# A change to a kernel

A Trainium2 kernel in raw Bass. Each change is traced through the code before it is run; then its result is given, and at the end why.

## The inputs

From the reference program:

~~~python
kernel_name = 'mk_hybrid_d1_jaxref_r8_f18a81'
~~~

The reference program's inputs, by name, type and shape:

~~~text
L0_attn_a_hidden_states: float32 [1, 2048, 256]
L0_attn_a_Wq_idx: float32 [256, 256]
L0_attn_a_bq_idx: float32 [256]
L0_attn_a_Wk_idx: float32 [256, 256]
L0_attn_a_bk_idx: float32 [256]
L0_attn_a_idx_w: float32 [4]
L0_attn_a_w_ctrl: float32 [256]
L0_attn_a_b_ctrl: float32 []
L0_attn_a_Wq: float32 [256, 3072]
L0_attn_a_W_dkv: float32 [256, 128]
L0_attn_a_kv_norm_w: float32 [64]
L0_attn_a_W_ukv: float32 [64, 4096]
L0_attn_a_Wo: float32 [2048, 256]
L0_attn_b_w_dkv: float32 [128, 256]
L0_attn_b_w_q: float32 [256, 256]
L0_attn_b_w_uk: float32 [256, 128]
L0_attn_b_w_uv: float32 [256, 128]
L0_attn_b_w_o: float32 [256, 256]
L0_ffn_gate_w: float32 [256, 8]
L0_ffn_w1: float32 [8, 256, 224]
L0_ffn_w2: float32 [8, 224, 256]
L0_ffn_w3: float32 [8, 256, 224]
L0_ffn_sw1: float32 [256, 224]
L0_ffn_sw2: float32 [224, 256]
L0_ffn_sw3: float32 [256, 224]
L0_ffn_expert_bias: float32 [8]
~~~

## The kernel

This version passes the check below. Parts that the changes do not touch are left out, as marked.

~~~python
from contextlib import ExitStack
import concourse.bass as bass
from concourse import mybir
F32 = mybir.dt.float32
F32R = mybir.dt.float32r
BF16 = mybir.dt.bfloat16
U32 = mybir.dt.uint32
I32 = mybir.dt.int32
ALU = mybir.AluOpType
ACT = mybir.ActivationFunctionType
AX = mybir.AxisListType
P = 128
S = 2048
D = 256
NT = S // P
KC = D // P
CH = 512
NCH = S // CH
LN_EPS = 1e-5
NEG = -1.0e9
HA, DN, DR, DV, RANK = 16, 128, 64, 128, 64
# ... lines 22 to 24 left out
GH = 4
LAG, FLIP_AT, SCORES_BY, Y_AT, PROJECT_AT = 3, 0.4, 0.75, (0.1, 0.3), 1 + 3e-6
SCALE_A = 1.0 / float(DN + DR) ** 0.5
HB = 16
DHB = D // HB
SLOPE = 0.0625
KVB = 128
SCALE_B = float(DHB) ** -0.5
R_LO, R_HI2, R_ALIBI, R_MAX = 16, 32, 48, 49
HIDE = -1.0e30
E, HID, TOPK = 8, 224, 2
EE = E + 1
HH = HID // 2
SLOTS = TOPK * S // P + E
# ... lines 39 to 50 left out
        self.eng, self.sem, self.n = eng, sem, 0
# ... lines 52 to 60 left out
    def sb(self, name, shape, dt=F32):
        return self.enter_context(self.nc.sbuf_tensor(f"{self.tag}_{name}", shape, dt))
    def sem(self, name):
        self.used.append(self.enter_context(self.nc.semaphore(f"{self.tag}_{name}")))
        return self.used[-1]
# ... lines 66 to 73 left out
def layernorm(nc, tag, x, xT, bank, ident, mean, rstd):
    DEEP = 4
    with Phase(nc, tag) as phase:
        sb, sem = phase.sb, phase.sem
# ... lines 78 to 81 left out
        xn = [sb(f"xn{p}", [P, D]) for p in range(DEEP)]
# ... lines 83 to 89 left out
        with nc.Block() as block:
            @block.vector
            def _(dve):
                with dve.Fori(0, NT // DEEP) as i:
                    for p in range(DEEP):
                        at = bass.ds(i * DEEP + p, 1)
# ... lines 96 to 112 left out
                with dve.Fori(0, NT // DEEP) as i:
                    for p in range(DEEP):
                        t = i * DEEP + p
# ... lines 116 to 119 left out
            def _(act):
                act.wait_ge(var_ready, 1)
                nc.scalar.activation(std[:], var[:], ACT.Sqrt).then_inc(std_ready, 1)
                act.sem_inc(stored, DEEP)
                with act.Fori(0, NT // DEEP) as i:
                    for p in range(DEEP):
                        t = i * DEEP + p
                        act.wait_ge(turned, t + 1 + DEEP)
                        nc.scalar.activation(xT[:, :, bass.ds(t * P, P)],
# ... lines 129 to 131 left out
            def _(pe):
                pe.sem_inc(turned, DEEP)
                with pe.Fori(0, NT // DEEP) as i:
                    for p in range(DEEP):
                        t = i * DEEP + p
                        pe.wait_ge(xn_ready, t + 1)
                        pe.wait_ge(stored, t + 1)
                        for c in range(KC):
                            last = nc.tensor.transpose(bank[p][:, c * P:(c + 1) * P], xn[p][:, c * P:(c + 1) * P],
                                                       ident[:])
                        last.then_inc(turned, 1)
def index_mask(nc, arg, x, xT, bank, const, bias, empty, filled, sent):
    with Phase(nc, "ix") as phase:
        sb, sem = phase.sb, phase.sem
# ... lines 146 to 156 left out
        with Phase(nc, "ixp") as inner:
# ... lines 158 to 163 left out
            zeros = sbi("zeros", [P, SLOTS // 4, D])
# ... lines 165 to 179 left out
            with nc.Block() as block:
                @block.sync
                def _(sp):
# ... lines 183 to 195 left out
                    for n in range(4):
                        sp.dma_start(sent[n * SLOTS // 4 * P:(n + 1) * SLOTS // 4 * P, :].rearrange("(n p) d -> p n d", p=P),
# ... lines 198 to 204 left out
                def _(pe):
                    pe.wait_ge(loaded, LOADS * 16)
                    for n in range(HI * NCH):
# ... lines 208 to 210 left out
                        for k in range(KC):
                            last = nc.tensor.matmul(bank[n % 4][:], w_k[:, k, h, :, :].rearrange("p a d -> p (a d)"),
                                                    xT[:, k, c * CH:(c + 1) * CH], start=k == 0, stop=k == KC - 1)
# ... lines 214 to 230 left out
                def _(dve):
# ... lines 232 to 236 left out
                    nc.vector.tensor_reduce(pooled[:], xT[:], AX.X, ALU.add).then_inc(pooled_ready, 1)
# ... lines 238 to 278 left out
        for g in range(NT // GT):
            index_scores(nc, f"ixs{g}", g, xT, bank, w_q, b_q, q_stack, k_stack, k_lo, qs, relu, weight, scores, high, low)
            index_threshold(nc, f"ixt{g}", g, bank, const, scores, kth, masked, junk_act, row, flag, aim, shift,
                            places, best, pick, bad_row, unsolved, top, bias, empty, filled)
def index_scores(nc, tag, g, xT, bank, w_q, b_q, q_stack, k_stack, k_lo, qs, relu, weight, scores, high, low):
    with Phase(nc, tag) as phase:
        sem = phase.sem
# ... lines 286 to 297 left out
        with nc.Block() as block:
            @block.gpsimd
            def _(pool):
                pool.wait_ge(low_done, HI * QC)
                def stage(t, p):
                    pool.wait_ge(dotted, (t + 1) * NCH * HI)
                    nc.gpsimd.tensor_copy(qs[p][:], q_stack[:, :, slice(t * P, t * P + P) if isinstance(t, int) else
                                                            bass.ds(t * P, P)].bitcast(F32)).then_inc(staged, 1)
# ... lines 306 to 314 left out
                for t in range(2):
                    stage(t, t)
                with pool.Fori(0, GT // 2 - 1) as i:
                    for p in range(2):
                        join(i * 2 + p)
                        stage(i * 2 + p + 2, p)
# ... lines 321 to 323 left out
            def _(pe):
                pe.sem_inc(dotted, NCH * HI * 2)
                for n in range(HI * QC):
                    h, c = divmod(n, QC)
                    for k in range(KC):
                        last = nc.tensor.matmul(bank[n][:], w_q[:, k, h, :, :].rearrange("p a d -> p (a d)"),
                                                xT[:, k, g * GT * P + c * CH:g * GT * P + (c + 1) * CH],
# ... lines 331 to 391 left out
def index_threshold(nc, tag, g, bank, const, scores, kth, masked, junk_act, row, flag, aim, shift, places, best, pick,
# ... lines 393 to 395 left out
    with Phase(nc, tag) as phase:
        sem = phase.sem
# ... lines 398 to 405 left out
        with nc.Block() as block:
# ... lines 407 to 425 left out
            def _(pe):
                pe.wait_ge(bad_ready, 1)
                nc.tensor.matmul(bank[7][:, 0:1], const["mean"][:], bad_row[:], start=True, stop=True).then_inc(summed, 1)
            @block.vector
            def _(dve):
# ... lines 431 to 582 left out
                for j in range(GT):
                    t = g * GT + j
                    diag = bias[:, TRI[t + 1] - P:TRI[t + 1]]
                    step(tensor(diag, diag, const["causal"][:], ALU.min))
# ... lines 587 to 594 left out
def prepare_a(nc, arg, x, xT, bank, const, k_hi, k_lo, c_stack, w_all, w_out, nowhere, rope, xT_rows):
    with Phase(nc, "pa") as phase:
        sb, sem = phase.sb, phase.sem
# ... lines 598 to 631 left out
        with nc.Block() as block:
            @block.sync
            def _(sp):
# ... lines 635 to 649 left out
                sp.dma_start(xT_rows, xT[:]).then_inc(x_in, 16)
# ... lines 651 to 653 left out
            def _(pe):
                pe.wait_ge(dkv_in, 16)
                for t in range(NT):
                    for k in range(KC):
                        last = nc.tensor.matmul(bank[t // 4][:, t % 4 * P:(t % 4 + 1) * P], xT[:, k, t * P:(t + 1) * P],
# ... lines 659 to 676 left out
                for t in range(NT):
                    last = nc.tensor.transpose(bank[t // 4][:, t % 4 * P:(t % 4 + 1) * P], keys[:, t, :], const["ident"][:])
# ... lines 679 to 681 left out
                for t in range(NT):
                    last = nc.tensor.matmul(bank[4][0:RANK, 0:P], keys[:, t, 0:RANK], const["mean"][:],
# ... lines 684 to 686 left out
                for h in range(HA):
                    last = nc.tensor.matmul(bank[5][:, 0:D], mean_c[:], w_out[0:RANK, h, :], start=h == 0, stop=h == HA - 1)
                last.then_inc(mean_done, 1)
            @block.scalar
            def _(act):
# ... lines 692 to 704 left out
                for n in range(HA // 2):
                    act.wait_ge(absorbed, 4 + n + 1)
                    nc.scalar.activation(w_out[:, 2 * n:2 * n + 2, :], bank[4 + n % 4].rearrange("p (a n) -> p a n", a=2),
# ... lines 708 to 751 left out
def attention_a(nc, arg, x, xT, bank, const, k_hi, k_lo, c_stack, bias, empty, filled, w_all, w_out, nowhere, rope, xT_rows):
# ... lines 753 to 757 left out
    RING = 4
    with Phase(nc, "aa") as phase:
        sb, sem = phase.sb, phase.sem
# ... lines 761 to 765 left out
        prob = [[sb(f"prob0{h}", [P, S - P])[:] for h in range(GH)],
                [xT[:, h, :] for h in range(KC)] + [sb(f"prob1{h}", [P, S])[:] for h in range(KC, GH)]]
# ... lines 768 to 773 left out
        inv = [sb(f"inv{p}", [P, GH]) for p in range(2)]
# ... lines 775 to 796 left out
        score_bank, turn_bank, out_bank = bank[0:2], bank[2:2 + RING], bank[6]
        y_bank = q_bank = bank[7]
        def plan(t, left, scored, flipped, queried):
            todo = []
            for j in range(t + 1):
                todo.append((j / (t + 1), ("turn", j)))
                todo.append(((j + LAG) / (t + 1) + 2e-6, ("weigh", j)))
            if left:
                todo += [(Y_AT[pair], ("y", pair)) for pair in range(GH // 2)]
            if scored:
                n = GH * chunks[(t + 1) % NT]
                for k in range(n):
                    todo.append(((k + 0.5) / n * SCORES_BY, ("score", *divmod(k, chunks[(t + 1) % NT]))))
            if flipped:
                todo.append((FLIP_AT, ("flip",)))
            if queried:
                todo.append((PROJECT_AT, ("project",)))
            return [what for _, what in sorted(todo, key=lambda one: one[0])]
# ... lines 815 to 828 left out
        with nc.Block() as block:
# ... lines 830 to 857 left out
            def _(pe):
# ... lines 859 to 869 left out
                def flip(i, t):
# ... lines 871 to 873 left out
                    for h in range(GH):
                        last = nc.tensor.transpose(q_bank[:, h * P:(h + 1) * P], q_nat[:, h, :], const["ident"][:])
# ... lines 876 to 888 left out
                def turn(i, t, j):
# ... lines 890 to 893 left out
                    for h in range(GH):
                        last = nc.tensor.transpose(turn_bank[(TB[t] + j) % RING][:, h * P:(h + 1) * P],
                                                   prob[t % 2][h][:, j * P:(j + 1) * P], const["ident"][:])
                    last.then_inc(turned, 1)
                def weigh(i, t, j):
                    g, n = i * NT + t, i * TN + TB[t] + j
                    out, ring = out_bank, (TB[t] + j) % RING
# ... lines 901 to 907 left out
                def leave(i, t, pair):
# ... lines 909 to 913 left out
                    for h in range(2 * pair, 2 * pair + 2):
                        head = i * GH + h
                        last = nc.tensor.matmul(y_bank[:, h % 2 * D:(h % 2 + 1) * D], out_t[:, h * P:(h + 1) * P],
                                                w_out[:, head if isinstance(head, int) else bass.ds(head, 1), :],
# ... lines 918 to 950 left out
            def _(act):
# ... lines 952 to 970 left out
                def split_turned(i, t, j):
# ... lines 972 to 974 left out
                    nc.scalar.activation(pt_hi[(TB[t] + j) % RING][:], turn_bank[(TB[t] + j) % RING], ACT.Copy).then_inc(pt_hi_done, 1)
                def keep(i, t):
# ... lines 977 to 979 left out
                    nc.scalar.activation(out_t[:], out_bank, ACT.Copy).then_inc(kept, 1)
# ... lines 981 to 1002 left out
            def _(dve):
# ... lines 1004 to 1022 left out
                def split_turned(i, t, j):
# ... lines 1024 to 1026 left out
                    nc.vector.tensor_tensor(pt_lo[ring][:], turn_bank[(TB[t] + j) % RING], pt_hi[ring][:].bitcast(F32),
                                            ALU.subtract).then_inc(pt_lo_done, 1)
                def invert(i, t):
# ... lines 1030 to 1032 left out
                    nc.vector.reciprocal(inv[t % 2][:], total[t % 2][:]).then_inc(total_turned, 1)
                    dve.wait_ge(total_turned, g + 1)
                    nc.vector.tensor_scalar(inv[t % 2][:], inv[t % 2][:], filled[:, t:t + 1], None,
                                            ALU.mult).then_inc(inv_done, 1)
                def add(i, t, pair):
# ... lines 1038 to 1040 left out
                    for h in range(2 * pair, 2 * pair + 2):
                        dve.wait_ge(x_added, g * GH + h + 4 * GH)
                        nc.vector.scalar_tensor_tensor(out=x[:, t, :], in0=y_bank[:, h % 2 * D:(h % 2 + 1) * D],
                                                       scalar=inv[t % 2][:, h:h + 1], in1=x[:, t, :],
# ... lines 1045 to 1074 left out
def prepare_b(nc, arg, xT, bank, stash, values):
    with Phase(nc, "pb") as phase:
        sb, sem = phase.sb, phase.sem
# ... lines 1078 to 1089 left out
        RING = 4
        FIRST_Q, FIRST_K, FIRST_V, ALL = NCH, NCH + KC * NCH, NCH + 2 * KC * NCH, NCH + 2 * KC * NCH + NT // 2
        with nc.Block() as block:
# ... lines 1093 to 1098 left out
                for n in range(2 * KC):
                    name, m = "qk"[n // KC], n % KC
                    sp.wait_ge(lo_done, NCH * (n + 1))
                    for which in ("_hi", "_lo"):
                        sp.dma_start(stash[name + which][m * P:(m + 1) * P, :], part[name + which][:, m, :].bitcast(F32)).then_inc(stashed, 16)
                sp.wait_ge(stashed, 2 * 2 * KC * 16)
            @block.gpsimd
            def _(pool):
                nc.gpsimd.memset(values[:, :, :, DHB:], 1.0).then_inc(ones_done, 1)
            @block.tensor
            def _(pe):
                pe.wait_ge(loaded, 4 * 16)
                for n in range(ALL):
                    if n >= RING:
                        pe.wait_ge(stored, n - RING + 1)
                    if FIRST_Q <= n - RING < FIRST_V:
                        pe.wait_ge(lo_done, n - RING - FIRST_Q + 1)
                    out = bank[n % RING]
                    if n < FIRST_Q:
                        for k in range(KC):
                            last = nc.tensor.matmul(out[:], w_dkv[:, k, :], xT[:, k, n * CH:(n + 1) * CH],
                                                    start=k == 0, stop=k == KC - 1)
                    elif n < FIRST_K:
                        m, c = divmod(n - FIRST_Q, NCH)
                        for k in range(KC):
                            last = nc.tensor.matmul(out[:], w_q[:, k, m * P:(m + 1) * P], xT[:, k, c * CH:(c + 1) * CH],
                                                    start=k == 0, stop=k == KC - 1)
                    elif n < FIRST_V:
                        m, c = divmod(n - FIRST_K, NCH)
                        pe.wait_ge(stored, NCH)
                        last = nc.tensor.matmul(out[:], w_uk[:, m * P:(m + 1) * P], c_kv[:, c * CH:(c + 1) * CH],
                                                start=True, stop=True)
                    else:
                        for j in range(2):
                            t = 2 * (n - FIRST_V) + j
                            last = nc.tensor.matmul(out[:, j * D:(j + 1) * D], c_kv[:, t * P:(t + 1) * P], w_uv[:],
                                                    start=True, stop=True)
                    last.then_inc(done, 1)
            @block.scalar
            def _(act):
                for n in range(ALL):
                    act.wait_ge(done, n + 1)
                    have = bank[n % RING][:]
                    if n < FIRST_Q:
                        into, scale = c_kv[:, n * CH:(n + 1) * CH], 1.0
                    elif n < FIRST_V:
                        m, c = divmod((n - FIRST_Q) % (KC * NCH), NCH)
                        name, scale = ("q_hi", SCALE_B) if n < FIRST_K else ("k_hi", 1.0)
                        into = part[name][:, m, c * CH:(c + 1) * CH]
                    else:
                        t = 2 * (n - FIRST_V)
                        into, scale = values[:, :, t:t + 2, 0:DHB].rearrange("p h t d -> p t h d"), 1.0
                        have = have.rearrange("p (t h d) -> p t h d", t=2, d=DHB)
                    nc.scalar.activation(into, have, ACT.Copy, scale=scale).then_inc(stored, 1)
            @block.vector
            def _(dve):
                for n in range(FIRST_Q, FIRST_V):
                    m, c = divmod((n - FIRST_Q) % (KC * NCH), NCH)
                    name, scale = ("q", SCALE_B) if n < FIRST_K else ("k", 1.0)
                    dve.wait_ge(stored, n + 1)
                    cols = slice(c * CH, (c + 1) * CH)
                    nc.vector.scalar_tensor_tensor(out=part[name + "_lo"][:, m, cols], in0=bank[n % RING][:], scalar=scale,
                                                   in1=part[name + "_hi"][:, m, cols].bitcast(F32),
# ... lines 1162 to 1167 stand in the diff
        k_stack = [sb(f"k_stack{p}", [P, S], F32R) for p in range(NB)]
        after_wide = sb("after_wide", [P, 2, P])
        after = sb("after", [P, 2, P], BF16)
        ident16 = sb("ident16", [P, P], BF16)
        same = xT
        w_out = sb("w_out", [P, KC, D])
        part_max = [sb(f"part_max{p}", [P, 2, NT]) for p in range(2)]
        row_max = [sb(f"row_max{p}", [P, NT]) for p in range(2)]
        neg_max = [sb(f"neg_max{p}", [NT, P], F32R) for p in range(2)]
        prob = [sb(f"prob{n}", [P, CH]) for n in range(4)]
# ... lines 1178 to 1188 stand in the diff
        s_ready = sem("s_ready")
        s_used = sem("s_used")
        max_ready = sem("max_ready")
        max_out = sem("max_out")
        max_in = sem("max_in")
        t_ready = sem("t_ready")
        t_taken = sem("t_taken")
        pv_done = sem("pv_done")
        kept = sem("kept")
        act_go = sem("act_go")
        buffers_set = sem("buffers_set")
        inv_done = sem("inv_done")
        o_done = sem("o_done")
        o_turned = sem("o_turned")
        o_t_done = sem("o_t_done")
# ... lines 1204 to 1209 stand in the diff
                   for c in range(NCH) for kb in range(4 * (c + 1))]
        NSU, NTU = len(S_UNITS), len(T_UNITS)
        AHEAD = 6
        ENDS = [sum(4 * (k + 1) for k in range(c + 1)) for c in range(NCH)]
        SLOTS = NTU + 1 + NCH
        def order(h):
            todo = [n % NSU for n in range(AHEAD, AHEAD + NSU) if h + 1 + n // NSU < HB]
            columns = sum(S_UNITS[n][2] for n in todo)
            steps, sent, turn_at = [], 0, None
# ... lines 1219 to 1225 stand in the diff
                    if one == NSU - 1:
                        turn_at = n + 3
                if n == turn_at:
                    steps.append(("turn",))
                if n >= 2:
                    steps.append(("weigh", n - 2))
                if n - 4 in ENDS[:-1]:
                    steps.append(("flip", ENDS.index(n - 4)))
            if turn_at is not None and turn_at >= NTU + 2:
                steps.append(("turn",))
            return steps + [("s", n) for n in todo] + [("flip", NCH - 1)]
        def slots(steps):
            return {what: n for n, what in enumerate(w for w in steps if w[0] in ("t", "turn", "flip"))}
        USUAL = order(0)
        TURN = slots(USUAL)[("turn",)]
# ... lines 1241 to 1249 stand in the diff
                                               (k_stack, 0, "k_hi"), (k_stack, R_LO, "k_hi"), (k_stack, R_HI2, "k_lo")):
                        sp.dma_start(stack[b][first:first + DHB, :].bitcast(F32), stash[name][rows, :]).then_inc(staged[b], 16)
                    sp.dma_start(v_stack[b][:], values[:, h if isinstance(h, int) else bass.ds(h, 1), :, :]).then_inc(staged[b], 16)
                def send_max(h, slot, b):
                    sp.wait_ge(t_taken, slot + 1 + 2)
                    sp.dma_start(max_rows, neg_max[b % 2][:].bitcast(F32)).then_inc(max_out, 16)
                    sp.wait_ge(max_out, h * 16 + 16)
# ... lines 1257 to 1269 stand in the diff
                with sp.Fori(0, HB // NB - 1) as i:
                    for b in range(NB):
                        h = i * NB + b
                        send_max(h + 1, h * SLOTS + 1 + TURN, (b + 1) % NB)
                        sp.wait_ge(pv_done, (h + 1) * NTU + 4)
                        stage(h + NB, b)
                for h in range(HB - NB, HB - 1):
                    send_max(h + 1, h * SLOTS + 1 + slots(order(h))[("turn",)], (h + 1) % NB)
            @block.tensor
            def _(pe):
                pe.sem_inc(pv_done, 4)
                def s_piece(h, b, n, turn):
                    t, k0, w = S_UNITS[n]
                    if n == 0:
                        pe.wait_ge(staged[b], turn * 7 * 16 + 7 * 16)
                    pe.wait_ge(s_used, h * NSU + n + 1)
                    for c in range(0, w, CH):
                        cw = min(CH, w - c)
                        diag = k0 + c + cw == (t + 1) * P
                        if diag:
                            nc.tensor.matmul(s_bank[n % 2][:, c + cw - P:c + cw], ident16[:], after[:, 0, :],
                                             start=True, stop=False, skip_group_check=True)
                        last = nc.tensor.matmul(s_bank[n % 2][:, c:c + cw], q_stack[b][0:R_MAX, t * P:(t + 1) * P],
                                                k_stack[b][0:R_MAX, k0 + c:k0 + c + cw], start=not diag, stop=True,
                                                skip_group_check=True)
                    last.then_inc(s_ready, 1)
                def turn_max(h, b, slot, bank_of):
                    pe.wait_ge(max_ready, h + 1)
                    pe.wait_ge(t_taken, slot + 1)
                    nc.tensor.transpose(bank_of[0:NT, 0:P], row_max[b % 2][:], const["ident"][:]).then_inc(t_ready, 1)
                def t_piece(h, b, n, slot, bank_of):
                    c, kb, q0, w = T_UNITS[n]
                    if n == 0:
                        pe.wait_ge(max_in, h * 16 + 16)
                    pe.wait_ge(t_taken, slot + 1)
                    diag = kb >= 4 * c
                    if diag:
                        nc.tensor.matmul(bank_of[:, 0:P], ident16[:], after[:, 1, :], start=True, stop=False,
                                         skip_group_check=True)
                    last = nc.tensor.matmul(bank_of[:, 0:w], k_stack[b][0:R_MAX + 1, kb * P:(kb + 1) * P],
                                            q_stack[b][0:R_MAX + 1, q0:q0 + w], start=not diag, stop=True,
                                            skip_group_check=True)
                    last.then_inc(t_ready, 1)
                def weigh(h, b, n, slot):
                    c, kb, q0, w = T_UNITS[n]
                    pe.wait_ge(t_taken, slot + 1 + 2)
                    if kb == 0:
                        pe.wait_ge(kept, h * NCH + c + 1)
                    at = q0 - c * CH
                    parts = [(0, P, True), (P, w, False)] if kb >= 4 * c else [(0, w, False)]
                    for first, end, stop in parts:
                        if first < end:
                            last = nc.tensor.matmul(o_bank[c % 2][0:DHB + 1, at + first:at + end], v_stack[b][:, kb, :],
                                                    prob[n % 4][:, first:end], start=kb == 0 and first == 0, stop=stop,
                                                    skip_group_check=True)
                    last.then_inc(pv_done, 1)
                def flip(h, c, slot, bank_of):
                    pe.wait_ge(kept, h * NCH + c + 3)
                    pe.wait_ge(t_taken, slot + 1)
                    for j in range(CH // P):
                        last = nc.tensor.transpose(bank_of[:, j * P:(j + 1) * P], o_rows[c % 2][:, j * P:(j + 1) * P],
                                                   const["ident"][:])
                    last.then_inc(t_ready, 1)
                def step(h, b, turn, steps):
                    place = slots(steps)
                    later = 1
                    for what in steps:
                        slot = h * SLOTS + 1 + place.get(what, 0)
                        if what[0] == "s":
                            if what[1] == 0:
                                later = 2
                            s_piece(h + later, (b + later) % NB, what[1], turn + (b + later) // NB)
                        elif what[0] == "t":
                            t_piece(h, b, what[1], slot, t_bank[(1 + b + place[what]) % 2])
                        elif what[0] == "turn":
                            turn_max(h + 1, b + 1, slot, t_bank[(1 + b + place[what]) % 2])
                        elif what[0] == "flip":
                            flip(h, what[1], slot, t_bank[(1 + b + place[what]) % 2])
                        else:
# ... lines 1349 to 1356 stand in the diff
                pe.wait_ge(same_in, 2 * NB * 16)
                for n in range(NSU):
                    s_piece(0, 0, n, 0)
                turn_max(0, 0, 0, t_bank[0])
                for n in range(AHEAD):
                    s_piece(1, 1, n, 0)
                with pe.Fori(0, HB // NB - 1) as i:
                    for b in range(NB):
# ... lines 1365 to 1391 stand in the diff
                def step(h, b, steps):
                    place = slots(steps)
                    for what in steps:
                        slot, bank_of = h * SLOTS + 1 + place.get(what, 0), t_bank[(1 + b + place.get(what, 0)) % 2]
                        if what[0] == "turn":
                            negate(b + 1, slot, bank_of)
                        elif what[0] == "flip":
                            act.wait_ge(t_ready, slot + 1)
                            act.sem_inc(act_go, 1)
                            nc.scalar.activation(o_sums[:, 4 * what[1]:4 * what[1] + 4, h if isinstance(h, int) else bass.ds(h, 1), :],
                                                 bank_of[:].rearrange("p (j d) -> p j d", d=P)[:, :, 0:DHB + 1],
                                                 ACT.Copy).then_inc(t_taken, 1)
                        elif what[0] == "weigh":
                            if what[1] + 1 in ENDS:
                                c = ENDS.index(what[1] + 1)
                                act.wait_ge(pv_done, h * NTU + ENDS[c] + 4)
                                nc.scalar.activation(o_rows[c % 2][0:DHB + 1, :], o_bank[c % 2][0:DHB + 1, :], ACT.Copy).then_inc(kept, 1)
                        elif what[0] == "t":
                            n = what[1]
                            w = T_UNITS[n][3]
                            act.wait_ge(t_ready, slot + 1)
                            act.wait_ge(pv_done, h * NTU + n + 1)
                            nc.scalar.activation(prob[n % 4][:, 0:w], bank_of[:, 0:w], ACT.Exp).then_inc(t_taken, 1)
                negate(0, 0, t_bank[0])
                with act.Fori(0, HB // NB - 1) as i:
                    for b in range(NB):
                        step(i * NB + b, b, USUAL)
                for h in range(HB - NB, HB):
# ... lines 1420 to 1432 stand in the diff
                    nc.vector.memset(part_max[p][:], -BIG).then_inc(buffers_set, 1)
                    nc.vector.memset(o_rows[p][:], 0.0).then_inc(buffers_set, 1)
                dve.wait_ge(buffers_set, 4)
                dve.sem_inc(s_used, 2)
                def maxima(h, b, first, last):
                    for n in range(first, last):
                        t, k0, w = S_UNITS[n]
                        dve.wait_ge(s_ready, h * NSU + n + 1)
                        nc.vector.tensor_reduce(part_max[b % 2][:, k0 // (2 * CH), t:t + 1], s_bank[n % 2][:, 0:w],
                                                AX.X, ALU.max).then_inc(s_used, 1)
                    if last == NSU:
                        dve.wait_ge(s_used, h * NSU + NSU + 2)
                        nc.vector.tensor_tensor(row_max[b % 2][:], part_max[b % 2][:, 0, :], part_max[b % 2][:, 1, :],
                                                ALU.max).then_inc(max_ready, 1)
                def step(h, b, steps):
                    later = 1
                    for what in steps:
                        if what[0] == "s":
                            if what[1] == 0:
                                later = 2
                            maxima(h + later, b + later, what[1], what[1] + 1)
                maxima(0, 0, 0, NSU)
                maxima(1, 1, 0, AHEAD)
                with dve.Fori(0, HB // NB - 1) as i:
                    for b in range(NB):
# ... lines 1458 to 1474 stand in the diff
        sb, sem = phase.sb, phase.sem
        gate_w = sb("gate_w", [P, KC, E])
        prior = sb("prior", [P, E])
        before = sb("before", [P, P])
        number = sb("number", [P, SLOTS])
        top = sb("top", [P, NT])
        prob = sb("prob", [P, NT, E])
        biased = sb("biased", [P, NT, E])
        better = sb("better", [P, E, NT, E])
        rank = sb("rank", [P, NT, E])
        chosen = sb("chosen", [P, NT, E])
        total = sb("total", [P, NT, E])
        so_far = [sb(f"so_far{n}", [P, NT, E]) for n in range(2)]
        tiles = sb("tiles", [P, E])
        ends = [sb(f"ends{n}", [P, E]) for n in range(2)]
        place = sb("place", [P, NT, E])
        pick = sb("pick", [P, NT, E])
        part = sb("part", [P, NT, E])
        row = sb("row", [P, NT])
        passed = sb("passed", [P, SLOTS, E])
        expert = sb("expert", [P, SLOTS])
        gate_in = sem("gate_in")
        loaded = sem("loaded")
        logits_done = sem("logits_done")
        dve_step = sem("dve_step")
        shifted = sem("shifted")
        exp_done = sem("exp_done")
        chosen_done = sem("chosen_done")
        counted = sem("counted")
        with nc.Block() as block:
            @block.sync
            def _(sp):
                sp.dma_start(gate_w[:], arg["gate_w"].rearrange("(c p) e -> p c e", p=P)).then_inc(gate_in, 16)
                sp.dma_start(prior[:], arg["expert_bias"].partition_broadcast(P)).then_inc(gate_in, 16)
                sp.dma_start(before[:], arg["before"]).then_inc(gate_in, 16)
                sp.dma_start(number[:], arg["slot_number"].partition_broadcast(P)).then_inc(gate_in, 16)
                if load:
                    for c in range(KC):
                        rows = slice(c * P, (c + 1) * P)
                        for n, (routed, shared) in enumerate((("w1", "sw1"), ("w3", "sw3"))):
                            cols = slice(n * HID, (n + 1) * HID)
                            sp.dma_start(w13[:, c, 0:E, cols],
                                         arg[routed][:, rows, :].rearrange("e p f -> p e f")).then_inc(loaded, 16)
                            sp.dma_start(w13[:, c, E, cols], arg[shared][rows, :]).then_inc(loaded, 16)
                    for c in range(2):
                        rows = slice(c * HH, (c + 1) * HH)
                        sp.dma_start(w2[:, c, 0:E, :],
                                     arg["w2"][:, rows, :].rearrange("e p f -> p e f")).then_inc(loaded, 16)
                        sp.dma_start(w2[:, c, E, :], arg["sw2"][rows, :]).then_inc(loaded, 16)
                    sp.wait_ge(loaded, 12 * 16)
            @block.tensor
            def _(pe):
                pe.wait_ge(gate_in, 4 * 16)
                for t in range(NT):
                    for k in range(KC):
                        last = nc.tensor.matmul(bank[7][:, t * E:(t + 1) * E], xT[:, k, t * P:(t + 1) * P],
                                                gate_w[:, k, :], start=k == 0, stop=k == KC - 1)
                last.then_inc(logits_done, 1)
                pe.wait_ge(chosen_done, 1)
                nc.tensor.matmul(bank[6][:, 0:NT * E], before[:], chosen[:].rearrange("p t e -> p (t e)"),
                                 start=True, stop=True).then_inc(counted, 1)
                nc.tensor.matmul(bank[5][:, 0:NT * E], const["mean"][:], chosen[:].rearrange("p t e -> p (t e)"),
                                 start=True, stop=True).then_inc(counted, 1)
# ... lines 1538 to 1542 left out
            def _(dve):
# ... lines 1544 to 1618 left out
                shape = [P, SLOTS, E]
# ... lines 1620 to 1625 left out
def experts(nc, tag, arg, x, xT, bank, const, mean, rstd, w13, w2, load, sent, done, store=None):
    with Phase(nc, tag) as phase:
        sb, sem = phase.sb, phase.sem
        slot = sb("slot", [P, TOPK, NT], U32)
        gate = sb("gate", [P, TOPK, NT])
        owner = sb("owner", [P, SLOTS], U32)
        route(nc, tag + "g", arg, xT, bank, const, rstd, w13, w2, load, slot, gate, owner)
        ALL = NT + SLOTS
# ... lines 1634 to 1659 left out
        up_bank, turn_bank, y_bank, flip_bank = bank[0:2], bank[2:4], bank[4:6], bank[6:8]
# ... lines 1661 to 1678 left out
        with nc.Block() as block:
            @block.gpsimd
            def _(pool):
                for k in range(TOPK * NT):
                    t, m = divmod(k, TOPK)
                    pool.wait_ge(routed_ready, k + 1)
                    nc.gpsimd.indirect_dma_start(sent, bass.IndirectOffsetOnAxis(ap=slot[:, m, t:t + 1], axis=0),
# ... lines 1686 to 1690 left out
                for n in range(4):
                    pool.wait_ge(stored[n], SLOTS // 4 * 16)
# ... lines 1693 to 1700 left out
            def _(sp):
                def fetch(i, n):
                    sp.wait_ge(flipped, i * 4 + n - NT + 1)
                    sp.dma_start(rows_in[n][:], sent[rows(i, n), :]).then_inc(loaded[n], 16)
# ... lines 1705 to 1719 left out
            def _(pe):
# ... lines 1721 to 1730 left out
                def flip(i, n, tile):
                    pe.wait_ge(loaded[n], (i - NT // 4) * 16 + 16)
                    pe.wait_ge(xs_done, tile + 1)
                    for c in range(KC):
                        last = nc.tensor.transpose(flip_bank[n % 2][:, c * P:(c + 1) * P], rows_in[n][:, c * P:(c + 1) * P],
                                                   const["ident"][:])
# ... lines 1737 to 1744 left out
                def turn(n, tile):
                    pe.wait_ge(h_done, tile + 1 + 2)
                    pe.wait_ge(h_t_done, tile + 1)
                    for c in range(2):
                        last = nc.tensor.transpose(turn_bank[n % 2][0:HH, c * P:(c + 1) * P],
                                                   h[n % 2][:, c * HH:(c + 1) * HH], const["ident"][:])
# ... lines 1751 to 1778 left out
            def _(act):
                act.sem_inc(xs_done, 2)
                act.sem_inc(h_t_done, 2)
                def place(i, n, tile, shared):
                    if shared:
# ... lines 1784 to 1786 left out
                        have = xT[:, :, at]
# ... lines 1788 to 1792 left out
                def step(i, n, like):
# ... lines 1794 to 1801 left out
                    if there(like, 2):
                        act.wait_ge(turned, tile - 2 + 1 + 2)
                        act.wait_ge(down_done, tile - 2 + 1)
                        nc.scalar.activation(h_t[n % 2][:], turn_bank[n % 2][0:HH, 0:2 * P].rearrange("p (c n) -> p c n", c=2),
# ... lines 1806 to 1849 left out
def program(nc, arg, out):
    with ExitStack() as ctx:
        def sb(name, shape, dt=F32, scope=None):
            return (scope or ctx).enter_context(nc.sbuf_tensor(name, shape, dt))
        psum = ctx.enter_context(nc.psum_tensor("psum", [P, 8 * CH], F32))
        bank = [psum[:, n * CH:(n + 1) * CH] for n in range(8)]
        pair = [psum[:, n * 2 * CH:(n + 1) * 2 * CH] for n in range(2)]
        x = sb("x", [P, NT, D])
        xT = sb("xT", [P, KC, S])
        const = {"ident": sb("ident", [P, P]), "causal": sb("causal", [P, P], BF16), "mean": sb("mean", [P, P])}
        causal_wide = sb("causal_wide", [P, P])
        mean, rstd = sb("row_mean", [P, NT]), sb("row_rstd", [P, NT])
        sent = nc.dram_tensor("sent", (SLOTS * P, D), F32, kind="Internal").ap()
        done = nc.dram_tensor("done", (SLOTS * P, D), F32, kind="Internal").ap()
        x_in = ctx.enter_context(nc.semaphore("x_in"))
        with nc.Block() as block:
            @block.sync
            def _(sp):
                sp.dma_start(x[:], arg["hidden"].rearrange("(t p) d -> p t d", p=P)).then_inc(x_in, 16)
                sp.dma_start(const["ident"][:], arg["ident"]).then_inc(x_in, 16)
# ... lines 1870 to 1872 left out
            def _(dve):
                nc.vector.memset(const["mean"][:], 1.0 / S)
                dve.wait_ge(x_in, 3 * 16)
                nc.vector.tensor_copy(const["causal"][:], causal_wide[:])
        layernorm(nc, "ln1", x, xT, bank, const["ident"], mean, rstd)
        with ExitStack() as a:
# ... lines 1879 to 1881 left out
            index_mask(nc, arg, x, xT, bank, const, bias, empty, filled, sent)
# ... lines 1883 to 1886 left out
            w_out = sb("wa_out", [P, HA, D], F32, a)
# ... lines 1888 to 1890 left out
            prepare_a(nc, arg, x, xT, bank, const, k_hi, k_lo, c_stack, w_all, w_out, nowhere, rope, xT_rows)
            attention_a(nc, arg, x, xT, bank, const, k_hi, k_lo, c_stack, bias, empty, filled, w_all, w_out, nowhere, rope,
# ... lines 1893 to 1895 left out
        layernorm(nc, "ln2", x, xT, bank, const["ident"], mean, rstd)
        experts(nc, "f1", arg, x, xT, bank, const, mean, rstd, w13, w2, load=True, sent=sent, done=done)
        layernorm(nc, "ln3", x, xT, bank, const["ident"], mean, rstd)
        stash = {name: nc.dram_tensor(f"stash_{name}", (D, S), F32, kind="Internal").ap()
                 for name in ("q_hi", "q_lo", "k_hi", "k_lo")}
        with ExitStack() as b:
            values = sb("values", [P, HB, NT, DHB + 1], F32, b)
            prepare_b(nc, arg, xT, bank, stash, values)
            max_rows = nc.dram_tensor("max_rows", (NT, P), F32, kind="Internal").ap()
            attention_b(nc, arg, x, xT, pair, bank, const, stash, max_rows, values)
        layernorm(nc, "ln4", x, xT, bank, const["ident"], mean, rstd)
        experts(nc, "f2", arg, x, xT, bank, const, mean, rstd, w13, w2, load=False, sent=sent, done=done, store=out)
def kernel(**inputs):
# ... lines 1909 to 1915 left out
    lay = {
# ... lines 1917 to 1925 left out
        "b_uv_T": a[B + "w_uv"].T, "b_o_T": a[B + "w_o"].T,
# ... lines 1927 to 1938 left out
    lay["ident"] = np.eye(P, dtype=np.float32)
    lay["before"] = np.where(row < col, 1.0, 0.0).astype(np.float32)
    lay["slot_number"] = np.arange(SLOTS, dtype=np.float32)
# ... lines 1942 to 1944 left out
    lay["b_same"] = np.stack([np.stack([ones, zeros]), np.stack([np.float32(SLOPE) * np.arange(S, dtype=np.float32), ones])],
                             axis=1)
    nc = bacc.Bacc("TRN2", target_bir_lowering=False, num_devices=1)
    arrays, arg = {}, {}
# ... lines 1949 to 1951 left out
        arg[name] = nc.dram_tensor(f"in_{name}", value.shape, mybir.dt.from_np(value.dtype), kind="ExternalInput").ap()
# ... lines 1953 to 1956 left out
~~~

## The check

Each version is built for the chip and then run in the instruction-level simulator with its race detector on. The run must end, and the outputs must be finite and agree with the reference within bounds. A version can fail by a data race, a semaphore race, a deadlock, NaN or inf, wrong values, a read of memory that it has not written, or a refusal by the build. The simulator fills memory that was never written with NaN and refuses most reads of bytes that still belong to an earlier tile.

## Change 1, to the kernel above

~~~diff
--- before.py
+++ after.py
@@ -1162,6 +1162,7 @@
                                                    op0=ALU.mult, op1=ALU.subtract).then_inc(lo_done, 1)
 def attention_b(nc, arg, x, xT, bank2, bank, const, stash, max_rows, values):
     NB = 4
+    DEEP = 4
     with Phase(nc, "ab") as phase:
         sb, sem = phase.sb, phase.sem
         q_stack = [sb(f"q_stack{p}", [P, S], F32R) for p in range(NB)]
@@ -1178,11 +1179,13 @@
         v_stack = [sb(f"v_stack{p}", [P, NT, DHB + 1]) for p in range(NB)]
         o_rows = [sb(f"o_rows{p}", [P, CH]) for p in range(2)]
         o_sums = sb("o_sums", [P, NT, HB, DHB + 1])
-        inv = [sb(f"inv{p}", [P, HB, 1]) for p in range(2)]
-        o = [sb(f"o{p}", [P, D]) for p in range(2)]
-        o_t = [sb(f"o_t{p}", [P, KC, P]) for p in range(2)]
+        inv = [sb(f"inv{p}", [P, HB, 1]) for p in range(DEEP)]
+        o = [xT[:, 0, p * D:(p + 1) * D] for p in range(DEEP)]
+        o_t = [xT[:, 1, p * D:(p + 1) * D].rearrange("p (c n) -> p c n", c=KC) for p in range(DEEP)]
         consts_in = sem("consts_in")
+        same_loaded = sem("same_loaded")
         same_set = sem("same_set")
+        w_out_in = sem("w_out_in")
         same_in = sem("same_in")
         after_set = sem("after_set")
         staged = [sem(f"staged{p}") for p in range(NB)]
@@ -1204,6 +1207,7 @@
         out_done = sem("out_done")
         x_done = sem("x_done")
         s_bank, t_bank, o_bank = bank2, bank[4:6], bank[6:8]
+        turn_bank, out_bank = bank[0:DEEP], bank[DEEP:2 * DEEP]
         S_UNITS = [(t, 2 * CH * n, min(2 * CH, (t + 1) * P - 2 * CH * n))
                    for t in reversed(range(NT)) for n in range((t + 8) // 8)]
         T_UNITS = [(c, kb, max(c * CH, kb * P), (c + 1) * CH - max(c * CH, kb * P))
@@ -1219,7 +1223,7 @@
             for n in range(NTU + 2):
                 if n < NTU:
                     steps.append(("t", n))
-                while len(todo) > (2 if h + 2 < HB else 0) and sent < columns * (n + 1) / (NTU + 2):
+                while len(todo) > (1 if h + 2 < HB else 0) and sent < columns * (n + 1) / (NTU + 2):
                     one = todo.pop(0)
                     sent += S_UNITS[one][2]
                     steps.append(("s", one))
@@ -1241,9 +1245,9 @@
         with nc.Block() as block:
             @block.sync
             def _(sp):
-                sp.dma_start(same[0:2, :, :], arg["b_same"]).then_inc(consts_in, 16)
+                sp.dma_start(same[0:2, :, :], arg["b_same"]).then_inc(same_loaded, 16)
                 sp.dma_start(after_wide[:], arg["b_after"]).then_inc(consts_in, 16)
-                sp.dma_start(w_out[:], arg["b_o_T"].rearrange("(c p) n -> p c n", p=P)).then_inc(consts_in, 16)
+                sp.dma_start(w_out[:], arg["b_o_T"].rearrange("(c p) n -> p c n", p=P)).then_inc(w_out_in, 16)
                 def stage(h, b):
                     rows = slice(h * DHB, (h + 1) * DHB) if isinstance(h, int) else bass.ds(h * DHB, DHB)
                     for stack, first, name in ((q_stack, 0, "q_hi"), (q_stack, R_LO, "q_lo"), (q_stack, R_HI2, "q_hi"),
@@ -1257,13 +1261,14 @@
                     sp.dma_start(q_stack[b][R_MAX:R_MAX + 1, :].bitcast(F32),
                                  max_rows.rearrange("t q -> (t q)").unsqueeze(0)).then_inc(max_in, 16)
                     sp.wait_ge(max_in, h * 16 + 16)
-                for h in range(NB - 1):
-                    stage(h, h)
+                stage(0, 0)
                 sp.wait_ge(same_set, 2)
                 for b in range(NB):
                     for stack in (q_stack, k_stack):
                         sp.dma_start(stack[b][R_ALIBI:R_MAX + 1, :].bitcast(F32),
                                      stack[NB - 1][0:2, :].bitcast(F32)).then_inc(same_in, 16)
+                for h in range(1, NB - 1):
+                    stage(h, h)
                 sp.wait_ge(same_in, 2 * NB * 16)
                 stage(NB - 1, NB - 1)
                 send_max(0, 0, 0)
@@ -1349,8 +1354,10 @@
                             weigh(h, b, what[1], h * SLOTS + 1 + place[("t", what[1])])
                 def out_tile(t):
                     pe.wait_ge(o_t_done, t + 1)
+                    if t >= DEEP:
+                        pe.wait_ge(x_done, t - DEEP + 1)
                     for c in range(KC):
-                        last = nc.tensor.matmul(o_bank[t % 2][:, 0:D], o_t[t % 2][:, c, :], w_out[:, c, :],
+                        last = nc.tensor.matmul(out_bank[t % DEEP][:, 0:D], o_t[t % DEEP][:, c, :], w_out[:, c, :],
                                                 start=c == 0, stop=c == KC - 1)
                     last.then_inc(out_done, 1)
                 pe.wait_ge(after_set, 2)
@@ -1365,27 +1372,28 @@
                         step(i * NB + b, b, i, USUAL)
                 for h in range(HB - NB, HB):
                     step(h, h % NB, h // NB, order(h))
+                pe.wait_ge(w_out_in, 16)
                 pe.wait_ge(t_taken, HB * SLOTS + 2)
-                for t in range(NT):
-                    p = t % 2
-                    pe.wait_ge(o_done, t + 1)
+                pe.wait_ge(s_used, HB * NSU + 2)
+                for t in range(NT + 2):
+                    if t < NT:
+                        pe.wait_ge(o_done, t + 1)
+                        if t >= DEEP:
+                            pe.wait_ge(o_t_done, t - DEEP + 1)
+                        for c in range(KC):
+                            last = nc.tensor.transpose(turn_bank[t % DEEP][:, c * P:(c + 1) * P],
+                                                       o[t % DEEP][:, c * P:(c + 1) * P], const["ident"][:])
+                        last.then_inc(o_turned, 1)
                     if t >= 2:
-                        pe.wait_ge(x_done, t - 1)
-                    for c in range(KC):
-                        last = nc.tensor.transpose(t_bank[p][:, c * P:(c + 1) * P], o[p][:, c * P:(c + 1) * P],
-                                                   const["ident"][:])
-                    last.then_inc(o_turned, 1)
-                    if t:
-                        out_tile(t - 1)
-                out_tile(NT - 1)
+                        out_tile(t - 2)
             @block.scalar
             def _(act):
                 act.sem_inc(t_taken, 2)
                 act.sem_inc(kept, 2)
-                act.wait_ge(consts_in, 3 * 16)
-                act.wait_ge(buffers_set, 4)
+                act.wait_ge(same_loaded, 16)
                 for n, stack in enumerate((q_stack, k_stack)):
                     nc.scalar.activation(stack[NB - 1][0:2, :], same[0:2, n, :], ACT.Copy).then_inc(same_set, 1)
+                act.wait_ge(buffers_set, 4)
                 def negate(b, slot, bank_of):
                     act.wait_ge(t_ready, slot + 1)
                     nc.scalar.activation(neg_max[b % 2][:], bank_of[0:NT, 0:P], ACT.Copy, scale=-1.0).then_inc(t_taken, 1)
@@ -1420,13 +1428,13 @@
                     step(h, h % NB, order(h))
                 for t in range(NT):
                     act.wait_ge(o_turned, t + 1)
-                    if t >= 2:
-                        act.wait_ge(out_done, t - 1)
-                    nc.scalar.activation(o_t[t % 2][:], t_bank[t % 2][:, 0:D].rearrange("p (c n) -> p c n", c=KC),
+                    if t >= DEEP:
+                        act.wait_ge(out_done, t - DEEP + 1)
+                    nc.scalar.activation(o_t[t % DEEP], turn_bank[t % DEEP][:, 0:D].rearrange("p (c n) -> p c n", c=KC),
                                          ACT.Copy).then_inc(o_t_done, 1)
             @block.vector
             def _(dve):
-                dve.wait_ge(consts_in, 3 * 16)
+                dve.wait_ge(consts_in, 16)
                 nc.vector.tensor_copy(after[:], after_wide[:]).then_inc(after_set, 1)
                 nc.vector.tensor_copy(ident16[:], const["ident"][:]).then_inc(after_set, 1)
                 for p in range(2):
@@ -1458,17 +1466,20 @@
                         step(i * NB + b, b, USUAL)
                 for h in range(HB - NB, HB):
                     step(h, h % NB, order(h))
-                dve.wait_ge(t_taken, HB * SLOTS + 1 + 2 - 1)
-                for t in range(NT + 2):
-                    p = t % 2
+                dve.wait_ge(t_taken, HB * SLOTS + 2)
+                for t in range(NT + 3):
+                    p = t % DEEP
                     if t < NT:
                         nc.vector.reciprocal(inv[p][:], o_sums[:, t, :, DHB:]).then_inc(inv_done, 1)
-                    if t >= 2:
-                        dve.wait_ge(out_done, t - 1)
-                        nc.vector.tensor_tensor(x[:, t - 2, :], x[:, t - 2, :], o_bank[p][:, 0:D], ALU.add).then_inc(x_done, 1)
+                    if t >= 3:
+                        dve.wait_ge(out_done, t - 2)
+                        nc.vector.tensor_tensor(x[:, t - 3, :], x[:, t - 3, :], out_bank[(t - 3) % DEEP][:, 0:D],
+                                                ALU.add).then_inc(x_done, 1)
                     if t < NT:
                         dve.wait_ge(inv_done, t + 1)
-                        nc.vector.tensor_tensor(o[p][:].rearrange("p (h d) -> p h d", d=DHB), o_sums[:, t, :, 0:DHB],
+                        if t >= DEEP:
+                            dve.wait_ge(o_turned, t - DEEP + 1)
+                        nc.vector.tensor_tensor(o[p].rearrange("p (h d) -> p h d", d=DHB), o_sums[:, t, :, 0:DHB],
                                                 inv[p][:].to_broadcast([P, HB, DHB]), ALU.mult).then_inc(o_done, 1)
 def route(nc, tag, arg, xT, bank, const, rstd, w13, w2, load, slot, gate, owner):
     with Phase(nc, tag) as phase:
~~~

### Trace

1. The hunks, in the diff's order.
- `DEEP = 4` is a new constant in attention_b.
- `inv` goes from 2 to 4 buffers. `o` and `o_t` stop being allocations and become slices of `xT[:, 0, ...]` and `xT[:, 1, ...]`. New semaphores are `same_loaded` and `w_out_in`.
- `turn_bank = bank[0:4]` and `out_bank = bank[4:8]`.
- `order`: the held-back count goes from 2 to 1.
- SP: two loads move to their own semaphores, and `stage(1,1)` and `stage(2,2)` move after the `same_in` DMAs.
- PE: `out_tile` uses `out_bank`/`o_t` four deep with an `x_done` wait. The tail gains waits on `w_out_in` and `s_used` and now lags by two.
- ACT: early copies wait on `same_loaded` only, and the tail is four deep.
- DVE: `consts_in` is waited to 16, the tail runs `NT + 3` trips, and an `o_turned` wait is added.

2. Aliasing of `o` and `o_t` on xT. `same = xT`, so partitions 0:2 of xT hold `b_same`. Could a late DMA or an ACT read of `same` meet a write of `o`? The DMA is closed by `act.wait_ge(same_loaded, 16)`. The ACT reads increment `same_set`, SP waits for 2 and issues the `same_in` copies, PE waits for `2 * NB * 16`, and every `t_taken` follows from that. DVE writes `o` only after `dve.wait_ge(t_taken, HB * SLOTS + 2)`. ACT writes `o_t` only after `o_turned`. Slices: `o[p]` is row 0, columns 256p to 256p+255; `o_t[p]` is row 1, the same columns. No two overlap, since p reaches 3 and 4·256 = 1024 ≤ 2048. Every read of `o` or `o_t` follows its own tile's write (`o_done`, `o_t_done`). The old xT contents are not needed later: ln4 comes after attention_b and is handed `xT` as the output of its ACT copies.

3. Shapes. `o[p].rearrange("p (h d) -> p h d", d=DHB)` splits 256 into 16 by 16, matching `o_sums[:, t, :, 0:DHB]`. `o_t` becomes [128, 2, 128], the shape of the rearranged `turn_bank[...][:, 0:D]`. All are F32 at offsets that are multiples of 4 bytes, with partitions 0 to 127. SBUF use falls: four 1 KiB buffers per partition go and two 64-byte ones come.

4. Start-up waits. Does anyone still expect 48 on `consts_in`? It now receives one increment of 16, from `after_wide`; DVE waits for 16, and the ACT wait is replaced. `w_out` is read only in `out_tile`, after `pe.wait_ge(w_out_in, 16)`. ACT's copies into `stack[3][0:2]` touch neither `part_max` nor `o_rows`, so they do not need `buffers_set`; the wait for 4 still precedes `negate` and the `o_rows` copies.

5. SP order. Do the stages of heads 1 and 2 now collide with copies in flight? `stage` writes partitions 0 to 47 of stacks 1 and 2 plus `v_stack`; the copies write 48 and 49 and read `stack[3][0:2]`. These are disjoint. `stage(3, 3)`, which would overwrite the source rows, still comes after `sp.wait_ge(same_in, 2 * NB * 16)`. `send_max`, which rewrites partition 49, does too. No cycle arises: SP waits on `same_set`, ACT on `same_loaded`, whose DMA SP has already issued.

6. `order`. S_UNITS has 8·2 + 8·1 = 24 entries and T_UNITS 4+8+12+16 = 40. The list runs 6..23, then 0..5. Holding back 1 lets unit 4 of head h+2 move inside the loop. Columns total 17408, and 15616 are sent before unit 4, so it enters when 15616 < 17408(n+1)/42, at n = 37. Does this shift a slot? `slots` counts only t, turn and flip; `turn_at` is set by unit 23, popped with six left, so the limit is not binding there. PE and DVE both read this list, and the s sequence itself stays 6..23, 0..5, so `s_ready` and `s_used` counts are unchanged. The operands of head h+2 were staged after head h-2 (`stage(h + NB, b)`), well ahead.

7. Handing over the PSUM banks. Banks 0 to 3 were `s_bank`; their last readers are DVE reductions. `pe.wait_ge(s_used, HB * NSU + 2)` asks for 16·24 + 2, which is the two of `sem_inc` and every reduction, so all are complete. Banks 4 and 5 were `t_bank`: `t_taken` totals 2 + 1 (first negate) + 16·45 − 1 (head 15 has no turn) = 722 = HB·SLOTS + 2, so the wait means every reader and is reachable. Banks 6 and 7 were `o_bank`; each `kept` copy precedes its flip, and the flips are in `t_taken`.

8. Tail, PE. At t = 0: `o_done` 1, transposes into bank 0. At t = 2: bank 2, then `out_tile(0)` into bank 4 after `o_t_done` 1. At t = 4: bank 0 again after `o_t_done >= 1`, that is, ACT has read tile 0. At t = 6: `out_tile(4)` into bank 4 after `x_done >= 1`, that is, DVE has read tile 0's output. At t = 16 and 17: `out_tile(14)` and `out_tile(15)`. The accumulation groups start at `c == 0` and each output has its own bank, so no group clears another's written-bits.

9. Tail, ACT and DVE. ACT at t = 4 overwrites `o_t[0]` after `out_done >= 1`, so `out_tile(0)` has read it. DVE at t = 4 overwrites `o[0]` after `o_turned >= 1`, so PE has read it. `inv[0]` is rewritten at t = 4: at t = 3 DVE waited for `out_done` 1, which comes through `o_done` 1, so tile 0's multiply has finished. At t = 3, DVE adds x tile 0 from `out_bank[0]` after `out_done >= 1`. At t = 18 it waits for 16 and adds tile 15. All 16 tiles are added once.

10. Does the wider lag deadlock? DVE at t = 3 waits for `out_done` 1, which PE issues at its t = 2, needing `o_done` 3; DVE gave that at t = 2. In a middle trip, DVE t = 9 waits for `out_done` 7, from PE t = 8, needing `o_done` 9 (DVE t = 8), `o_t_done` 7 and `x_done` 3 (DVE t = 5). These are satisfied. At the end, PE t = 17 needs `x_done` 12, given at DVE t = 14. There is no cycle.

11. Bank collisions. The Trainium skill's page on PSUM says two engines on one bank and quadrant at once raise an error. PE writing turn bank t+1 and ACT reading bank t differ; DVE reads banks 4 to 7 only after `out_done`, and PE returns to such a bank after `x_done`.

12. Weighing. No fault was found in the printed lines. The riskiest new access is the transposes into banks 0 to 3, lately the score banks; `pe.wait_ge(s_used, HB * NSU + 2)` closes it. Next is `o` over xT, closed by `o_turned` and the full `t_taken` count. The forecast is that the version passes.

Verdict before the run: it passes the check (chance of passing: 91 in 100).

### Result

The version passed the check.

## Why change 1 passed

A near version deadlocked:

~~~text
DeadlockException: Deadlock detected!
simulate(): machine quiescent with 20 timeline(s) still parked — deadlock:
  core 0 I-20639: parked on SemWait { wait: SyncWait { sync_type: semaphore, id: 110, ant_name: Some("ab_t_taken"), wait_mode: sem_ge_imm, wait_value: Some(723), wait_reg: None }, receive_overhead_ns: 12 }
  core 0 I-22719: parked on SemWait { wait: SyncWait { sync_type: semaphore, id: 124, ant_name: Some("ab_o_turned"), wait_mode: sem_ge_imm, wait_value: Some(1), wait_reg: None }, receive_overhead_ns: 8 }
[cut]
~~~

From that version to this one:

~~~diff
--- before.py
+++ after.py
@@ -1374,5 +1374,5 @@
                     step(h, h % NB, h // NB, order(h))
                 pe.wait_ge(w_out_in, 16)
-                pe.wait_ge(t_taken, HB * SLOTS + 1 + 2)
+                pe.wait_ge(t_taken, HB * SLOTS + 2)
                 pe.wait_ge(s_used, HB * NSU + 2)
                 for t in range(NT + 2):
@@ -1467,5 +1467,5 @@
                 for h in range(HB - NB, HB):
                     step(h, h % NB, order(h))
-                dve.wait_ge(t_taken, HB * SLOTS + 1 + 2)
+                dve.wait_ge(t_taken, HB * SLOTS + 2)
                 for t in range(NT + 3):
                     p = t % DEEP
~~~

The tail could most easily have broken at its gate, where `pe.wait_ge(t_taken, HB * SLOTS + 2)` and the same wait on DVE must be both sufficient and reachable.

ACT supplies `t_taken` as follows: 2 from `act.sem_inc(t_taken, 2)`, 1 from the first `negate`, and per head 40 "t", 4 "flip" and 1 "turn". The last head has no "turn", so the total is 2 + 1 + 16·45 − 1 = 722, which is `HB * SLOTS + 2`. The wait therefore passes only when every reader of `t_bank` has finished. The `o_bank` readers have finished too, since each flip waits on `kept`. `s_used` reaches 2 + 16·24 = 386 in the same way and frees banks 0 to 3.

The near version wrote `HB * SLOTS + 1 + 2` = 723 on PE and DVE. Its message shows a wait on `ab_t_taken` for 723, a value no increment can supply. The wait for `ab_o_turned` at 1 is likely ACT's `act.wait_ge(o_turned, t + 1)` at t = 0, starved because PE never transposed. The message names no engine.

The deciding rule is the code's own arithmetic: a wait may not exceed the sum of the increments.

The trace in hindsight. The forecast was right. Step 7 decided it: it summed `t_taken` to 722 with the missing last turn, exactly the count that the near version overshot by one.

Step 2 is false in "every `t_taken` follows from that": two of the 722 come from `act.sem_inc(t_taken, 2)`, before any copy. The closure survives, since 722 needs all the later increments.

The recounts agree: 24 and 40 units, 15616 columns and n = 37, `s_used` 386, `out_done` 16 at t = 18, `x_done` 12 for PE's t = 17.

The result settles, for the simulator only, the doubts on banks, xT slices and deadlock. A chip was not run. Step 2's claim that the old xT contents are not needed later leans on left-out lines, those of `layernorm`.

To carry over. When a rewritten tail waits for a semaphore's final count, sum every increment, the initial `sem_inc` and any iteration that omits a step included. Check that the wait equals the sum: one more hangs, and fewer may release a bank or buffer early.
